# A change to a kernel

A Trainium2 kernel in raw Bass. Each change is traced through the code before it is run; then its result is given, and at the end why.

## The inputs

From the reference program:

~~~python
kernel_name = 'mk_flamingo_gated_d2_seqx_r4_02be8a'
~~~

The reference program's inputs, by name, type and shape:

~~~text
x: float32 [4, 512, 256]
ctx_1024: float32 [4, 64, 256]
g_xattn: float32 [2]
g_ffn: float32 [2]
L0_xattn_Wq: float32 [256, 256]
L0_xattn_Wk: float32 [256, 256]
L0_xattn_Wv: float32 [256, 256]
L0_xattn_Wo: float32 [256, 256]
L0_ffn_gate_w: float32 [8, 256]
L0_ffn_W1: float32 [8, 256, 1024]
L0_ffn_b1: float32 [8, 1024]
L0_ffn_W2: float32 [8, 1024, 256]
L0_ffn_b2: float32 [8, 256]
L0_ffn_sW1: float32 [256, 1024]
L0_ffn_sb1: float32 [1024]
L0_ffn_sW2: float32 [1024, 256]
L0_ffn_sb2: float32 [256]
L1_xattn_Wq: float32 [256, 256]
L1_xattn_bq: float32 [256]
L1_xattn_Wk: float32 [256, 256]
L1_xattn_bk: float32 [256]
L1_xattn_Wv: float32 [256, 256]
L1_xattn_bv: float32 [256]
L1_xattn_ln_gamma: float32 [256]
L1_xattn_ln_beta: float32 [256]
L1_ffn_Wr: float32 [256, 8]
L1_ffn_W1: float32 [8, 256, 1024]
L1_ffn_b1: float32 [8, 1024]
L1_ffn_W2: float32 [8, 1024, 256]
L1_ffn_b2: float32 [8, 256]
~~~

## The kernel

This version passes the check below. Parts that the changes do not touch are left out, as marked.

~~~python
from contextlib import ExitStack
import numpy as np
import concourse.bass as bass
from concourse import mybir
F32 = mybir.dt.float32
F16 = mybir.dt.float16
BF16 = mybir.dt.bfloat16
I32 = mybir.dt.int32
U8 = mybir.dt.uint8
ACT = mybir.ActivationFunctionType
ALU = mybir.AluOpType
AX = mybir.AxisListType.X
P = 128
B, S, D = 4, 512, 256
SC, H, DH = 64, 16, 16
E, F = 8, 1024
T = B * S
TT = T // P
TB = S // P
DC = D // P
FC = F // P
HP = H // 2
SHARED = E
ROUTED = (2 * T + E * (P - 1)) // P
# ... lines 25 to 27 left out
EPS = 1e-5
SLOT = 4 * 2048
SRING = 4
RAW = 2
RAW1 = RAW + 4
def constants():
    p = np.arange(P)
    c = {}
    c["before"] = (p[:, None] < p[None, :]) * 1.0
# ... lines 37 to 43 stand in the diff
    c["full"] = np.broadcast_to(P * np.arange(TT), (P, TT))
# ... lines 45 to 50 stand in the diff
        at += v.shape[1]
# ... lines 52 to 57 stand in the diff
         "L1_xattn_bv", "L1_xattn_ln_gamma", "L1_xattn_ln_beta", "L1_ffn_Wr", "L1_ffn_W1", "L1_ffn_b1",
         "L1_ffn_W2", "L1_ffn_b2"]
def build(nc, a, const, out):
    with ExitStack() as ctx:
        def sb(name, shape, dt):
            return ctx.enter_context(nc.sbuf_tensor(name, shape, dt))
        def sem(name):
            return ctx.enter_context(nc.semaphore(name))
        def dram(name, shape, dt):
            return nc.dram_tensor(name, shape, dt, kind="Internal").ap()
# ... lines 68 to 70 left out
        kv_bias_dram = dram("kv_bias_dram", [P, B * D], F32)
        weights = sb("weights", [P, E + 1, SLOT], F16)
# ... lines 73 to 79 stand in the diff
            return const_early[:, at:at + n] if at < EARLY else const_sb[:, at - EARLY:at - EARLY + n]
        ident = cst("ident")
        ident16 = sb("ident16", [P, P], F16)
        before16 = sb("before16", [P, P], BF16)
        ones16 = sb("ones16", [P, P], BF16)
        gates = sb("gates", [P, 6], F32)
        b1_cols = [sb(f"b1_cols{n}", [P, FC, E + 1 - n], F32) for n in range(2)]
        gate_cols = sb("gate_cols", [P, 2, DC, E], F32)
# ... lines 88 to 95 stand in the diff
        pick = [sb(f"pick{k}", [P, TT, E], F32) for k in range(2)]
# ... lines 97 to 102 stand in the diff
        gather_row = sb("gather_row", [P, ROUTED + 1], I32)
        add_row = sb("add_row", [P, ROUTED + 1], I32)
        gather_now = sb("gather_now", [P, 2], I32)
# ... lines 106 to 114 left out
        x_sb = x_arena[:, :].rearrange("p (t d) -> p t d", t=TT)
# ... lines 116 to 122 left out
        work = sb("work", [P, 4096], F32)
        xln = work[:, 0:2048].rearrange("p (k t d) -> p k t d", k=2, t=TB)
        xlnT = work[:, 2048:4096].rearrange("p (k c s) -> p k c s", k=2, c=DC)
# ... lines 126 to 137 left out
        k_pair = row_arena[:, 2088:3112].bitcast(F16).rearrange("p (l c b m) -> p l c b m", l=2, c=DC, b=B)
        v_pair = row_arena[:, 3112:4136].bitcast(F16).rearrange("p (l b d) -> p l b d", l=2, b=B)
# ... lines 140 to 146 stand in the diff
        q_pair = att[:, 6144:7168].bitcast(F16).rearrange("p (l c s) -> p l c s", l=2, c=DC)
        o_pair = [att[:, at:at + 1024].bitcast(F16).rearrange("p (l c s) -> p l c s", l=2, c=DC) for at in (7168, 5120)]
# ... lines 149 to 156 left out
        ctxT = pre[:, 6144:6656].rearrange("p (c s) -> p c s", c=DC)
        bq_wide = pre[:, 7168:7424].rearrange("p (c m) -> p c m", c=DC)
# ... lines 159 to 165 left out
        from_tile = [w[:, 0:TT * (ROUTED + 2)].rearrange("p (t i) -> p t i", t=TT) for w in scratch]
        tile_hot = [w[:, 704:704 + TT * (ROUTED + 1)].bitcast(F16).rearrange("p (k t i) -> p k t i", k=2, t=TT) for w in scratch]
        row_hot = [w[:, 1408:1408 + TT * P].bitcast(F16).rearrange("p (k t r) -> p k t r", k=2, t=TT) for w in scratch]
        late = row_arena[:, :]
        kvm = late[:, 0:2048].rearrange("p (b c e) -> p b c e", b=B, c=DC)
# ... lines 171 to 182 stand in the diff
        in_const, in_ctx, in_w, in_w1, in_few, in_bias, in_sb2 = (sem(n) for n in ("in_const", "in_ctx", "in_w", "in_w1", "in_few", "in_bias", "in_sb2"))
        in_x = [sem(f"in_x{b}") for b in range(B)]
        in_raw = [sem(f"in_raw{k}") for k in range(RAW + 12)]
        padded = sem("padded")
        pad_ready = sem("pad_ready")
        consts_ready = sem("consts_ready")
        g_ready = sem("g_ready")
        var_ready, rstd_ready = sem("var_ready"), sem("rstd_ready")
        dve_step = sem("dve_step")
        pe_setup, dve_setup, act_setup = sem("pe_setup"), sem("dve_setup"), sem("act_setup")
        kv_stored = sem("kv_stored")
        ln_done, tp_done, xlnT_ready, xlnT_used = sem("ln_done"), sem("tp_done"), sem("xlnT_ready"), sem("xlnT_used")
        x_hi, x_pair_ready = sem("x_hi"), sem("x_pair_ready")
        q_done, q_hi, q_ready = sem("q_done"), sem("q_hi"), sem("q_ready")
# ... lines 197 to 203 stand in the diff
        late_in = sem("late_in")
        logits_done = sem("logits_done")
        diff_ready, sig_ready = sem("diff_ready"), sem("sig_ready")
        picked_ready, count_done, routed = sem("picked_ready"), sem("count_done"), sem("routed")
        rows_hi, rows_lo = sem("rows_hi"), sem("rows_lo")
        x_stored = [[sem(f"x_stored{n}_{b}") for b in range(B)] for n in range(2)]
        s_turned, s_xT_ready, s_up_done, s_gelu_done = sem("s_turned"), sem("s_xT_ready"), sem("s_up_done"), sem("s_gelu_done")
# ... lines 211 to 217 stand in the diff
        out_stored = sem("out_stored")
        def per_layer(name):
            return [sem(f"{name}_{n}") for n in range(2)]
# ... lines 221 to 235 left out
        def split_to(n, u, low):
            e, m, half = unit(n, u)
            if m == 0:
                at = 2048 * low + 1024 * half
                return weights[:, e, at:at + 1024].rearrange("p (g d) -> p g d", d=D)
            at = 4096 + 2048 * half
# ... lines 242 to 244 left out
        AHEAD = 8
        PLACE = 12
# ... lines 247 to 251 left out
        def raw_at(n, u):
# ... lines 253 to 255 left out
            e, at = (PLACE // 4 - 1 + (k - RAW) // 4, (k - RAW) % 4) if n == 0 else (SHARED, k - RAW - AHEAD)
# ... lines 257 to 282 left out
        def tile_loop(eng, n, body):
            assert ROUTED % 2 == 1
            last = body(0, 0, 0, None)
            body(1, 0, 1, last)
            with eng.Fori(0, (ROUTED - 3) // 2) as t:
                last = body(2 * t + 2, t + 1, 0, None)
# ... lines 289 to 297 left out
        ATTENTION_SPLITS = 4 * 4
        def attention_splits(b):
            at = [ATTENTION_SPLITS * i // (2 * B) for i in range(2 * B + 1)]
            return range(at[2 * b], at[2 * b + 1]), range(at[2 * b + 1], at[2 * b + 2])
        def attention1_splits(b):
            first, count = RAW1, unit_count[1] - RAW1
# ... lines 304 to 310 left out
        x_rows = a["x"].rearrange("b s d -> (b s) d")
        def batch_of(rows, b):
# ... lines 313 to 319 stand in the diff
                sp.dma_start(w_in[:, w, :, :], attend0_src(w).rearrange("(c p) i -> p c i", p=P)).then_inc(ready, 16)
            def load_x(b):
                sp.dma_start(x_sb[:, TB * b:TB * b + TB, :], batch_of(x_rows, b)).then_inc(in_x[b], 16)
# ... lines 323 to 329 left out
            sp.dma_start(gate_cols[:, 1, :, :], a["L1_ffn_Wr"].rearrange("(c p) e -> p c e", p=P)).then_inc(in_few, 16)
# ... lines 331 to 334 left out
            sp.dma_start(gates[:, 0:2], a["g_xattn"].partition_broadcast(P)).then_inc(in_bias, 16)
            sp.dma_start(gates[:, 2:4], a["g_ffn"].partition_broadcast(P)).then_inc(in_bias, 16)
            load_x(2)
            load_x(3)
            for w in range(4, 7):
# ... lines 340 to 346 stand in the diff
                    split_done(sp, 0, unit_count[0] - 1)
                elif n == 1 and u < RAW1:
                    sp.wait_ge(s_down_done, B * FC)
# ... lines 350 to 352 left out
                if e == SHARED:
                    src = (a["L0_ffn_sW1"], a["L0_ffn_sW2"])[m]
                else:
                    src = a[f"L{n}_ffn_W{m + 1}"][e, :, :]
                if m == 0:
                    sp.dma_start(raw_at(n, u).rearrange("p g d -> p (g d)"), src[half * P:half * P + P, :]).then_inc(in_raw[raw_no(n, u)], 16)
                else:
# ... lines 360 to 367 stand in the diff
                load_unit(0, u)
# ... lines 369 to 375 left out
            def store_rows(n):
                sp.wait_ge(words_ready, n + 1)
# ... lines 378 to 386 left out
            def load_ahead():
# ... lines 388 to 390 left out
                sp.dma_start(kvm.rearrange("p b c e -> p (b c e)"), kv_dram).then_inc(late_in, 16)
# ... lines 392 to 397 stand in the diff
            for u in range(26, 28):
# ... lines 399 to 420 left out
        def _(pool):
# ... lines 422 to 424 left out
            nc.gpsimd.memset(minus_half[:, :], -0.5).then_inc(consts_ready, 1)
            pool.wait_ge(consts_ready, 4)
# ... lines 427 to 433 stand in the diff
                hi = rows_out[:, TB * b:TB * b + TB, 0:D]
                nc.gpsimd.tensor_tensor(rows_out[:, TB * b:TB * b + TB, D:2 * D], xln[:, s % 2, :, :], hi, ALU.subtract).then_inc(rows_lo, 1)
            def shared_low(m):
                pool.wait_ge(s_hi_done, m + 1)
                nc.gpsimd.tensor_tensor(s_pair[:, m % SRING, 1, :], s_hid[:, m % 2, :], s_pair[:, m % SRING, 0, :], ALU.subtract).then_inc(s_lo_done, 1)
            def ffn_rows(n):
# ... lines 440 to 454 left out
                def add(j, k):
# ... lines 456 to 474 left out
                pool.wait_ge(row_in[1][n], 16 * ((ROUTED + 1) // 2))
            def split(n, u):
                pool.wait_ge(scaled, sum(by_pool(n, v) for v in range(u + 1)))
                nc.gpsimd.tensor_tensor(split_to(n, u, 1), raw_at(n, u), split_to(n, u, 0), ALU.subtract).then_inc(split_lo[1], 1)
            def probs_low(n):
# ... lines 480 to 508 stand in the diff
            expert_at = [pe.alloc_register(f"expert_at{k}") for k in range(2)]
            w1_at = [[[BlockAddress(f"w1_at{f}_{c}_{l}", 2048 * l + 1024 * c + P * f, P, True) for l in range(2)]
                      for c in range(DC)] for f in range(FC)]
            w2_at = [BlockAddress(f"w2_at{f}", 4096 + 2 * D * f, 2 * D, False) for f in range(FC)]
            pe.wait_ge(in_const, 32)
# ... lines 514 to 517 left out
            m.then_inc(pe_setup, 1)
            def weight_turned(i, w):
                for c in range(DC):
                    for o in range(DC):
                        m = nc.tensor.transpose(bank[i][:, c * D + o * P:c * D + o * P + P], w_in[:, w, o, c * P:c * P + P], ident)
                return m
            pe.wait_ge(in_w, 16 * 4)
# ... lines 525 to 530 stand in the diff
                for f in range(FC):
                    at = 128 * n + f * ne
                    nc.tensor.transpose(bank[7][:, at:at + ne], b1_rows[n][0:ne, f * P:f * P + P], ident[0:ne, 0:ne])
            for c in range(DC):
# ... lines 535 to 568 stand in the diff
                return nc.tensor.matmul(out, lhs[1], rhs[0], start=False, stop=last)
# ... lines 570 to 578 left out
            def project(b):
                pe.wait_ge(o_ready, DC * (b + 1))
                for t in range(TB):
# ... lines 582 to 584 left out
                    for c in range(DC):
# ... lines 586 to 592 stand in the diff
                    pe.wait_ge(o_ready, DC * b)
                for o in range(DC):
                    for c in range(DC):
# ... lines 596 to 603 stand in the diff
                        pe.wait_ge(prob_hi, n - 1)
                    c, g = h // 4, 32 * (h % 4)
# ... lines 606 to 616 stand in the diff
                for t in range(TB):
# ... lines 618 to 629 left out
            def second_keys(step):
                if step == 0:
                    for w in range(2):
                        for t in range(2):
                            for c in range(DC):
# ... lines 635 to 641 stand in the diff
                            m = nc.tensor.matmul(s_ps[b % 2][:, (b // 2 * DC + c) * P:(b // 2 * DC + c) * P + P], kv1[r, 0, b // 2, c * P:c * P + P],
# ... lines 643 to 649 stand in the diff
                                at = c * D + e * P
# ... lines 651 to 663 stand in the diff
                m = nc.tensor.matmul(counts, before16[:, :], picked16[:, :, :].rearrange("p t e -> p (t e)"), start=True, stop=False)
# ... lines 665 to 669 left out
            def row_table(n):
                pe.wait_ge(hot_ready, n + 1)
# ... lines 672 to 697 left out
            def shared_down(m):
                b, f = m // FC, m % FC
                pe.wait_ge(s_lo_done, m + 1)
                at = 4096 + 2 * D * f
# ... lines 702 to 734 left out
            def ffn(n):
# ... lines 736 to 802 left out
                down(ROUTED - 1, (ROUTED - 1) % 2, lambda f: None)
            pe.wait_ge(in_w1, 16 * 3)
# ... lines 805 to 828 stand in the diff
            ffn(1)
        @block.scalar
        def _(act):
            act.wait_ge(in_bias, 64)
            nc.scalar.activation(gates[:, 0:4], gates[:, 0:4], ACT.Tanh).then_inc(g_ready, 1)
            act.wait_ge(pe_setup, 2)
            for i in range(2):
                m = nc.scalar.activation(wT[:, i, :, :].rearrange("p c o -> p (c o)"), bank[1 + i][:, :], ACT.Copy)
            m.then_inc(act_setup, 1)
# ... lines 838 to 850 left out
            def rows(s):
                b = s % B
                act.wait_ge(ln_done, s + 1)
                if s >= 8:
                    act.wait_ge(x_updated, 2 * TT)
                nc.scalar.activation(rows_out[:, TB * b:TB * b + TB, 0:D], xln[:, s % 2, :, :], ACT.Copy).then_inc(rows_hi, 1)
            def turn_logits(n, b, rows_too):
                s = 8 * n + 4 + b
                if b > 1:
                    act.wait_ge(xlnT_used, 4 * n + b - 1)
                if b or n == 0:
# ... lines 862 to 875 stand in the diff
                    if n >= 2:
                        act.wait_ge(prob_lo[h % 2], n // 2)
                    nc.scalar.activation(probs[:, n % 2, :], s_ps[h % 2][:, :], ACT.Sigmoid, scale=float(DH) ** -0.5).then_inc(prob_done, 1)
# ... lines 879 to 886 stand in the diff
                for c in range(DC):
# ... lines 888 to 890 left out
                    nc.scalar.activation(o_pair[b % 2][:, 0, c, :], q_ps[c][:, :], ACT.Copy).then_inc(o_hi, 1)
                for u in late_:
# ... lines 893 to 899 stand in the diff
            m.then_inc(act_setup, 1)
            turn_logits(0, 1, False)
            turn_logits(0, 2, True)
            turn_logits(0, 3, True)
            act.wait_ge(pe_setup, 9)
            for b in range(B):
                m = nc.scalar.activation(kvm_out[:, b * 512:b * 512 + 512], bank[2 + b][:, :], ACT.Copy)
            m.then_inc(act_setup, 1)
# ... lines 908 to 966 left out
        def _(dve):
            V = nc.vector
            chain, norms = [0], [0]
            def link(ins):
                chain[0] += 1
                ins.then_inc(dve_step, 1)
                dve.wait_ge(dve_step, chain[0])
            dve.wait_ge(in_const, 32)
            dve.wait_ge(consts_ready, 4)
            V.tensor_copy(row16[:, :], cst("row"))
            V.tensor_copy(ident16[:, :], ident).then_inc(pad_ready, 1)
            link(V.tensor_copy(before16[:, :], cst("before")))
            dve.wait_ge(pe_setup, 1)
            ctx_ps = bank[6][:, :].rearrange("p (c s) -> p c s", c=DC)
            V.tensor_copy(ctxT[:, :, :], ctx_ps).then_inc(dve_setup, 1)
# ... lines 982 to 984 left out
            m.then_inc(dve_setup, 1)
            def weight_pairs():
                dve.wait_ge(act_setup, 2)
                for pair, i in ((wq_pair, 0), (wo_pair, 3)):
# ... lines 989 to 1003 stand in the diff
                        m = V.tensor_scalar(k_pair[:, 0, c, :, SC * j:SC * j + SC], kT[:, c, :, :], cst("kmask")[:, j:j + 1], None, ALU.mult)
                link(m)
                for c in range(DC):
                    for j in range(2):
                        m = V.scalar_tensor_tensor(k_pair[:, 1, c, :, SC * j:SC * j + SC], kT[:, c, :, :], cst("kmask")[:, j:j + 1],
                                                   k_pair[:, 0, c, :, SC * j:SC * j + SC], ALU.mult, ALU.subtract)
                m.then_inc(dve_setup, 1)
            def head_values():
                dve.wait_ge(pe_setup, 5)
# ... lines 1013 to 1017 left out
            def second_keys(step):
# ... lines 1019 to 1025 left out
                elif step == 1:
                    dve.wait_ge(pe_setup, 8)
                    for b in range(B):
                        for c in range(DC):
                            at = (b // 2 * DC + c) * P
                            m = V.tensor_tensor(kv_block[:, b, c, :], s_ps[b % 2][:, at:at + P], cst("kvmask"), ALU.mult)
                    m.then_inc(dve_setup, 1)
                else:
                    dve.wait_ge(pe_setup, 10)
                    V.tensor_copy(kvb_out[:, 0:512], q_ps[0][:, :])
                    V.tensor_copy(kvb_out[:, 512:1024], q_ps[1][:, :]).then_inc(dve_setup, 1)
# ... lines 1037 to 1065 stand in the diff
                    m = V.tensor_tensor(x_pair[:, s, 1, c, :], turn_ps(s)[c][:, :], x_pair[:, s, 0, c, :], ALU.subtract)
                m.then_inc(x_pair_ready, 1)
            def add_attention0(b):
                for t in range(TB):
                    n = TB * b + t
                    dve.wait_ge(proj_done, n + 1)
                    V.scalar_tensor_tensor(x_sb[:, n, :], p_ps[n % 2][:, 0:D], gates[:, 5:6], x_sb[:, n, :], ALU.mult, ALU.add).then_inc(x_updated, 1)
                dve.wait_ge(x_updated, TB * b + TB)
            def attention0(b):
                for c in range(DC):
# ... lines 1076 to 1090 stand in the diff
                    dve.wait_ge(o_hi, DC * b + c + 1)
                    V.tensor_tensor(o_pair[b % 2][:, 1, c, :], q_ps[c][:, :], o_pair[b % 2][:, 0, c, :], ALU.subtract).then_inc(o_ready, 1)
                    if c == 0 and b:
                        add_attention0(b - 1)
            def wide(ap, n):
                return ap.unsqueeze(2).broadcast_to([P, TT, n])
            def pick_experts(n):
                dve.wait_ge(xlnT_used, 4 * (n + 1))
                V.tensor_copy(lg[:, :, :].rearrange("p t e -> p (t e)"), p_ps[0][:, 0:TT * E]).then_inc(logits_done, 1)
# ... lines 1100 to 1111 left out
            def place_rows(n):
# ... lines 1113 to 1125 left out
                link(V.tensor_scalar(base_row[:, :], base_row[:, :], float(P), None, ALU.mult))
                link(V.tensor_tensor(r_a[:, :, :], r_a[:, :, :], base_row[:, :].unsqueeze(1).broadcast_to([P, TT, E]), ALU.add))
                for k in range(2):
# ... lines 1129 to 1142 stand in the diff
                    past = lg[:, 0:m, :]
                    link(V.tensor_tensor(past, cst("tile")[:, first:first + m].unsqueeze(2).broadcast_to([P, m, E]),
# ... lines 1145 to 1148 left out
            def row_tokens(n):
                dve.wait_ge(table_done, n + 1)
# ... lines 1151 to 1180 left out
            def ffn(n):
# ... lines 1182 to 1221 left out
                        result(j - 1, q - (0 if k else 1), 1 - k)
                turned(0, 0)
# ... lines 1224 to 1255 stand in the diff
            row_words_of(0)
            for u in shared_splits(0, FC):
# ... lines 1258 to 1266 left out
            shared_result(2)
            for u in shared_splits(3 * FC, 4 * FC):
# ... lines 1269 to 1304 stand in the diff
            row_tokens(1)
            ffn(1)
def kernel(**inputs):
# ... lines 1308 to 1315 left out
    const = nc.dram_tensor("in_const", CONST.shape, F32, kind="ExternalInput").ap()
# ... lines 1317 to 1320 left out
~~~

## The check

Each version is built for the chip and then run in the instruction-level simulator with its race detector on. The run must end, and the outputs must be finite and agree with the reference within bounds. A version can fail by a data race, a semaphore race, a deadlock, NaN or inf, wrong values, a read of memory that it has not written, or a refusal by the build. The simulator fills memory that was never written with NaN and refuses most reads of bytes that still belong to an earlier tile.

## Change 1, to the kernel above

~~~diff
--- before.py
+++ after.py
@@ -37,7 +37,7 @@
     c["vmask"] = ((np.arange(D)[None, :] // DH) % 2 == (p[:, None] // SC)) * 1.0
     c["kvmask"] = (p[:, None] // DH == p[None, :] // DH) * (float(DH) ** -0.5)
     c["kmask"] = ((p[:, None] // DH) % 2 == np.arange(2)[None, :]) * 1.0
-    c["row"] = np.broadcast_to(np.arange(P) - P, (P, P))
+    c["row"] = np.broadcast_to(np.arange(P), (P, P))
     c["ident"] = np.eye(P)
     c["rev"] = np.broadcast_to(E - np.arange(E), (P, E))
     c["upto"] = np.broadcast_to((np.arange(E)[None, :] <= np.arange(E)[:, None]).reshape(-1), (P, E * E))
@@ -45,6 +45,7 @@
     c["tile"] = np.broadcast_to(np.arange(ROUTED + 2), (P, ROUTED + 2))
     c["token"] = 1 + p[:, None] + P * np.arange(TT)[None, :]
     c["trash"] = 1 + T + p[:, None]
+    c["ones"] = np.ones((P, P))
     at, where = 0, {}
     for k, v in c.items():
         where[k] = (at, v.shape[1])
@@ -52,6 +53,7 @@
     return np.concatenate(list(c.values()), axis=1).astype(np.float32), where
 CONST, WHERE = constants()
 EARLY = WHERE["ident"][0]
+LATE = WHERE["ones"][0]
 NAMES = ["x", "ctx_1024", "g_xattn", "g_ffn", "L0_xattn_Wq", "L0_xattn_Wk", "L0_xattn_Wv", "L0_xattn_Wo",
          "L0_ffn_gate_w", "L0_ffn_W1", "L0_ffn_b1", "L0_ffn_W2", "L0_ffn_b2", "L0_ffn_sW1", "L0_ffn_sb1",
          "L0_ffn_sW2", "L0_ffn_sb2", "L1_xattn_Wq", "L1_xattn_bq", "L1_xattn_Wk", "L1_xattn_bk", "L1_xattn_Wv",
@@ -73,7 +75,7 @@
         weights_at = nc.sbuf_base - 2 * (E + 1) * SLOT
         weight_bytes = weights[:, :, :].rearrange("p e w -> p (e w)").bitcast(U8)
         raw = sb("raw", [P, RAW, 1024], F32)
-        const_sb = sb("const_sb", [P, CONST.shape[1] - EARLY], F32)
+        const_sb = sb("const_sb", [P, LATE - EARLY], F32)
         const_early = weights[:, 4:6, :].rearrange("p e w -> p (e w)").bitcast(F32)[:, 7424:7424 + EARLY]
         def cst(name):
             at, n = WHERE[name]
@@ -88,8 +90,8 @@
         padding_row = sb("padding_row", [P, 2 * D], F16)
         sb2_row = padding_row[:, 0:2 * D].bitcast(F32)
         ln_stats = sb("ln_stats", [P, TB, 6], F32)
-        ln_mv = sb("ln_mv", [P, TB, 2], F32)
-        ln_rstd = sb("ln_rstd", [P, TB], F32)
+        ln_mv = sb("ln_mv", [P, 2, TB, 2], F32)
+        ln_rstd = sb("ln_rstd", [P, 2, TB], F32)
         minus_half = sb("minus_half", [P, TB], F32)
         lg = sb("lg", [P, TT, E], F32)
         r_a = sb("r_a", [P, TT, E], F32)
@@ -97,6 +99,9 @@
         picked16 = sb("picked16", [P, TT + 1, E], BF16)
         top = [sb(f"top{k}", [P, TT], F32) for k in range(2)]
         order = [sb(f"order{k}", [P, TT], F32) for k in range(2)]
+        r_b = r_a[:, :, :].rearrange("p t e -> p (t e)")
+        place_i, row_i = (r_b[:, at:at + 2 * TT].bitcast(I32).rearrange("p (k t) -> p k t", k=2) for at in (0, 2 * TT))
+        row_at, tile_at = (r_b[:, at:at + TT].bitcast(F16).rearrange("p (k t) -> p k t", k=2) for at in (4 * TT, 5 * TT))
         gate_w = [sb(f"gate_w{k}", [P, TT], F32) for k in range(2)]
         place = [sb(f"place{k}", [P, TT], F32) for k in range(2)]
         row16 = sb("row16", [P, P], F16)
@@ -140,7 +145,7 @@
         x_pair = work[:, :].bitcast(F16).rearrange("p (b l c s) -> p b l c s", b=B, l=2, c=DC)
         att = weights[:, 6:8, :].rearrange("p e w -> p (e w)").bitcast(F32)
         prob_pair = att[:, 0:4096].bitcast(F16).rearrange("p (h l s) -> p h l s", h=HP, l=2)
-        xln0 = att[:, 0:2048].rearrange("p (k t d) -> p k t d", k=2, t=TB)
+        xln0 = work[:, 2048:4096].rearrange("p (k t d) -> p k t d", k=2, t=TB)
         wq_pair = att[:, 4096:4608].bitcast(F16).rearrange("p (l c o) -> p l c o", l=2, c=DC)
         wo_pair = att[:, 4608:5120].bitcast(F16).rearrange("p (l c o) -> p l c o", l=2, c=DC)
         wT = att[:, 5120:6144].rearrange("p (w c o) -> p w c o", w=2, c=DC)
@@ -171,12 +176,15 @@
         kvb = late[:, 2048:3072].rearrange("p (b d) -> p b d", b=B)
         gamma = late[:, 3072:3328]
         beta = late[:, 3328:3584]
+        ones_row = late[0:1, 3584:3584 + P]
         bank = [ctx.enter_context(nc.psum_tensor(f"bank{i}", [P, 512], F32)) for i in range(8)]
         tp_ps, q_ps, s_ps, p_ps = bank[0:2], bank[2:4], bank[4:6], bank[6:8]
         xT_ps = [bank[k][:, 0:256].bitcast(F16) for k in range(2)]
         h_ps = [bank[2:4], bank[4:6]]
         def turn_ps(s):
-            return s_ps if s in (0, 2) else tp_ps
+            return s_ps if s == 0 else tp_ps
+        def normed(s):
+            return xln0[:, s, :, :] if s < 2 else xln[:, s % 2, :, :]
         y_ps = bank[6:8]
         s_h_ps, s_y_ps = bank[0:2], bank[2:6]
         s_xT_ps = bank[6][:, :].bitcast(F16).rearrange("p (c r) -> p c r", c=2 * DC)
@@ -197,7 +205,7 @@
         score_done, prob_done, prob_hi = sem("score_done"), sem("prob_done"), sem("prob_hi")
         prob_lo = [sem(f"prob_lo{k}") for k in range(2)]
         o_done, o_hi, o_ready = sem("o_done"), sem("o_hi"), sem("o_ready")
-        attended = sem("attended")
+        attended, beta_ready, beta_added = sem("attended"), sem("beta_ready"), sem("beta_added")
         proj_done, x_updated = sem("proj_done"), sem("x_updated")
         split_hi, scaled = sem("split_hi"), sem("scaled")
         split_lo = [sem(f"split_lo{k}") for k in range(2)]
@@ -211,7 +219,7 @@
         s_hi_done, s_down_done = sem("s_hi_done"), sem("s_down_done")
         s_lo_done = sem("s_lo_done")
         s_biased, s_added = sem("s_biased"), sem("s_added")
-        words_ready, hot_ready, table_done = sem("words_ready"), sem("hot_ready"), sem("table_done")
+        words_ready, hot_ready, table_done = (sem(n) for n in ("words_ready", "hot_ready", "table_done"))
         rows_stored = [sem(f"rows_stored{n}") for n in range(2)]
         b2_in = [sem(f"b2_in{n}") for n in range(2)]
         x_back = [sem(f"x_back{b}") for b in range(B)]
@@ -313,7 +321,7 @@
             return rows[b * S:(b + 1) * S, :].rearrange("(t p) d -> p t d", p=P)
         @block.sync
         def _(sp):
-            sp.dma_start(const_sb[:, :], const[:, EARLY:]).then_inc(in_const, 16)
+            sp.dma_start(const_sb[:, :], const[:, EARLY:LATE]).then_inc(in_const, 16)
             sp.dma_start(const_early, const[:, 0:EARLY]).then_inc(in_const, 16)
             sp.dma_start(ctx_in[:, :, :], a["ctx_1024"].rearrange("b s d -> (b s) d").rearrange("(t p) d -> p t d", p=P)).then_inc(in_ctx, 16)
             def load_w(w, ready):
@@ -340,7 +348,7 @@
                 load_w(w, in_w1)
             def load_unit(n, u):
                 if n == 0 and 4 <= u < AHEAD:
-                    sp.wait_ge(pe_setup, 3)
+                    sp.wait_ge(pe_setup, 4)
                 if n == 0 and u >= AHEAD + RAW:
                     split_done(sp, 0, u - RAW)
                 if n == 1 and u < RAW:
@@ -360,8 +368,8 @@
                     sp.dma_start(raw_at(n, u), src[half * F // 2:(half + 1) * F // 2, :].rearrange("(f p) d -> p f d", p=P))\
                       .then_inc(in_raw[raw_no(n, u)], 16)
             def store_kv():
-                sp.wait_ge(act_setup, 4)
-                sp.wait_ge(dve_setup, 9)
+                sp.wait_ge(act_setup, 5)
+                sp.wait_ge(dve_setup, 8)
                 sp.dma_start(kv_dram, kvm_out).then_inc(kv_stored, 16)
                 sp.dma_start(kv_bias_dram, kvb_out).then_inc(kv_stored, 16)
             for u in range(AHEAD + RAW):
@@ -392,6 +400,7 @@
                 sp.dma_start(kvb.rearrange("p b d -> p (b d)"), kv_bias_dram).then_inc(late_in, 16)
                 sp.dma_start(gamma, a["L1_xattn_ln_gamma"].partition_broadcast(P)).then_inc(late_in, 16)
                 sp.dma_start(beta, a["L1_xattn_ln_beta"].partition_broadcast(P)).then_inc(late_in, 16)
+                sp.dma_start(ones_row, const[0:1, LATE:LATE + P]).then_inc(late_in, 16)
                 for u in range(RAW1):
                     load_unit(1, u)
             store_rows(0)
@@ -427,7 +436,7 @@
             def reciprocal_roots(first, count):
                 for i in range(first, first + count):
                     pool.wait_ge(var_ready, i + 1)
-                    nc.gpsimd.tensor_tensor(ln_rstd[:, :], ln_rstd[:, :], minus_half[:, :], ALU.pow).then_inc(rstd_ready, 1)
+                    nc.gpsimd.tensor_tensor(ln_rstd[:, i % 2, :], ln_rstd[:, i % 2, :], minus_half[:, :], ALU.pow).then_inc(rstd_ready, 1)
             def rows(s):
                 b = s % B
                 pool.wait_ge(rows_hi, s // 8 * B + b + 1)
@@ -480,29 +489,37 @@
                 pool.wait_ge(prob_hi, n + 1)
                 h = n % HP
                 nc.gpsimd.tensor_tensor(prob_pair[:, h, 1, :], probs[:, n % 2, :], prob_pair[:, h, 0, :], ALU.subtract).then_inc(prob_lo[1], 1)
-            reciprocal_roots(0, B)
+            reciprocal_roots(0, 2)
             for b in range(B):
+                reciprocal_roots(b + 2, 1)
                 for h in range(1, HP, 2):
                     probs_low(HP * b + h)
                 if b >= 2:
-                    reciprocal_roots(b + 2, 1)
                     rows(b + 2)
-            for s in range(6, 8):
-                reciprocal_roots(s, 1)
-                rows(s)
+            reciprocal_roots(6, 2)
+            rows(6)
+            rows(7)
             for m in range(B * FC):
                 shared_low(m)
             ffn_rows(0)
+            pool.wait_ge(beta_ready, 1)
+            roots = 2 * B
+            reciprocal_roots(roots, 2)
             for b in range(B):
-                reciprocal_roots(2 * B + 2 * b, 2)
+                pool.wait_ge(ln_done, 9 + b)
+                nc.gpsimd.tensor_tensor(x_sb[:, TB * b:TB * b + TB, :], x_sb[:, TB * b:TB * b + TB, :],
+                                        beta.unsqueeze(1).broadcast_to([P, TB, D]), ALU.add).then_inc(beta_added, 1)
+                reciprocal_roots(roots + 2 + 2 * b if b < 2 else roots + 4 + b, 1)
                 for u in attention1_splits(b):
                     if by_pool(1, u):
                         split(1, u)
-            reciprocal_roots(4 * B, 1)
+                if b < 2:
+                    reciprocal_roots(roots + 3 + 2 * b, 1)
+            reciprocal_roots(4 * B, 2)
             for s in range(12, 16):
                 rows(s)
-                if s < 15:
-                    reciprocal_roots(s + B + 1, 1)
+                if s < 14:
+                    reciprocal_roots(s + 6, 1)
             ffn_rows(1)
         @block.tensor
         def _(pe):
@@ -525,6 +542,23 @@
             for w in range(4):
                 m = weight_turned(w, w)
             m.then_inc(pe_setup, 1)
+            def transposed(s):
+                pe.wait_ge(ln_done, s + 1)
+                if 2 <= s <= 4:
+                    pe.wait_ge(x_pair_ready, s)
+                elif s > 4:
+                    pe.wait_ge(xlnT_ready, s - 4)
+                for c in range(DC):
+                    for t in range(TB):
+                        m = nc.tensor.transpose(turn_ps(s)[c][:, t * P:t * P + P], normed(s)[:, t, c * P:c * P + P], ident)
+                m.then_inc(tp_done, 1)
+            transposed(0)
+            pe.wait_ge(act_setup, 1)
+            pe.wait_ge(dve_setup, 1)
+            for o in range(DC):
+                for c in range(DC):
+                    m = nc.tensor.matmul(bank[1][:, o * D:o * D + D], wT[:, 0, c, o * P:o * P + P], ctxT[:, c, :], start=c == 0, stop=c == DC - 1)
+            m.then_inc(pe_setup, 1)
             pe.wait_ge(in_few, 16 * 6)
             for n in range(2):
                 ne = E + 1 - n
@@ -535,34 +569,12 @@
                 m = nc.tensor.transpose(bank[7][:, 256 + c * E:256 + c * E + E], gate_rows[:, c * P:c * P + P], ident[0:E, 0:E])
             m = nc.tensor.transpose(bank[7][:, 256 + DC * E:256 + DC * E + DC], bq_rows, ident[0:DC, 0:DC])
             m.then_inc(pe_setup, 1)
-            def transposed(s):
-                pe.wait_ge(ln_done, s + 1)
-                if s == 4:
-                    pe.wait_ge(x_pair_ready, B)
-                elif s > 4:
-                    pe.wait_ge(xlnT_ready, s - 4)
-                src = xln0 if s < B else xln
-                for c in range(DC):
-                    for t in range(TB):
-                        m = nc.tensor.transpose(turn_ps(s)[c][:, t * P:t * P + P], src[:, s % 2, t, c * P:c * P + P], ident)
-                m.then_inc(tp_done, 1)
-            transposed(0)
-            pe.wait_ge(act_setup, 1)
-            pe.wait_ge(dve_setup, 1)
-            for o in range(DC):
-                for c in range(DC):
-                    m = nc.tensor.matmul(bank[1][:, o * D:o * D + D], wT[:, 0, c, o * P:o * P + P], ctxT[:, c, :], start=c == 0, stop=c == DC - 1)
-            m.then_inc(pe_setup, 1)
-            pe.wait_ge(dve_setup, 4)
+            pe.wait_ge(act_setup, 3)
+            pe.wait_ge(dve_setup, 2)
             for b in range(B):
                 for c in range(DC):
                     m = nc.tensor.matmul(bank[6 + b // 2][:, b % 2 * D:b % 2 * D + D], ctxT2[:, c, b, :], wT[:, 1, c, :], start=c == 0, stop=c == DC - 1)
             m.then_inc(pe_setup, 1)
-            pe.wait_ge(dve_setup, 5)
-            transposed(1)
-            for s in range(2, B):
-                pe.wait_ge(x_pair_ready, s - 1)
-                transposed(s)
             def product_of_pairs(out, lhs, rhs, first, last):
                 nc.tensor.matmul(out, lhs[0], rhs[0], start=first, stop=False)
                 nc.tensor.matmul(out, lhs[0], rhs[1], start=False, stop=False)
@@ -586,7 +598,7 @@
                         m = product_of_pairs(p_ps[n % 2][:, 0:D], [o_pair[b % 2][:, l, c, t * P:t * P + P] for l in range(2)],
                                              [wo_pair[:, l, c, :] for l in range(2)], c == 0, c == DC - 1)
                     m.then_inc(proj_done, 1)
-            pe.wait_ge(dve_setup, 6)
+            pe.wait_ge(dve_setup, 3)
             for b in range(B):
                 pe.wait_ge(x_pair_ready, b + 1)
                 if b:
@@ -596,8 +608,10 @@
                         m = product_of_pairs(q_ps[o][:, :], [wq_pair[:, l, c, o * P:o * P + P] for l in range(2)],
                                              [x_pair[:, b, l, c, :] for l in range(2)], c == 0, c == DC - 1)
                 m.then_inc(q_done, 1)
+                if b == 0:
+                    pe.wait_ge(dve_setup, 4)
+                transposed(b + 1)
                 pe.wait_ge(q_ready, b + 1)
-                pe.wait_ge(x_pair_ready, B - 1)
                 for h in range(HP):
                     n = HP * b + h
                     if n >= 2:
@@ -606,11 +620,12 @@
                     m = product_of_pairs(s_ps[h % 2][:, :], [k_pair[g:g + 32, l, c, b, :] for l in range(2)],
                                          [q_pair[g:g + 32, l, c, :] for l in range(2)], True, True)
                     m.then_inc(score_done, 1)
+                if b == 0:
+                    pe.wait_ge(dve_setup, 5)
                 values(b, 0)
                 if b:
                     project(b - 1)
                 values(b, 1)
-            transposed(4)
             project(B - 1)
             def logits(n, s):
                 pe.wait_ge(xlnT_ready, s - 3)
@@ -635,7 +650,7 @@
                                 m = nc.tensor.matmul(q_ps[w][:, t * D:t * D + D], ctxT[:, c, t * P:t * P + P], wT1[:, w, c, :], start=c == 0, stop=c == DC - 1)
                     m.then_inc(pe_setup, 1)
                 elif step == 1:
-                    pe.wait_ge(dve_setup, 7)
+                    pe.wait_ge(dve_setup, 6)
                     for b in range(B):
                         r = slice(SC * (b % 2), SC * (b % 2) + SC)
                         for c in range(DC):
@@ -643,7 +658,7 @@
                                                  kv1[r, 1, b // 2, c * P:c * P + P], start=True, stop=True)
                     m.then_inc(pe_setup, 1)
                 elif step == 2:
-                    pe.wait_ge(dve_setup, 8)
+                    pe.wait_ge(dve_setup, 7)
                     for b in range(B):
                         for c in range(DC):
                             for e in range(DC):
@@ -651,13 +666,13 @@
                                 m = nc.tensor.matmul(bank[2 + b][:, at:at + P], w_in[:, 4, e, c * P:c * P + P], kv_block[:, b, e, :], start=True, stop=True)
                     m.then_inc(pe_setup, 1)
                 else:
-                    pe.wait_ge(act_setup, 4)
+                    pe.wait_ge(act_setup, 5)
                     for b in range(B):
                         for e in range(DC):
                             at = b % 2 * D + e * P
                             m = nc.tensor.matmul(q_ps[b // 2][:, at:at + P], bq_wide[:, e, :], kv_block[:, b, e, :], start=True, stop=True)
                     m.then_inc(pe_setup, 1)
-                    pe.wait_ge(dve_setup, 9)
+                    pe.wait_ge(dve_setup, 8)
             def router_counts(n):
                 pe.wait_ge(picked_ready, n + 1)
                 counts = p_ps[1][:, 0:(TT + 1) * E]
@@ -805,24 +820,28 @@
             for w in range(2):
                 m = weight_turned(4 + w, 5 + w)
             m.then_inc(pe_setup, 1)
-            pe.wait_ge(act_setup, 3)
+            pe.wait_ge(act_setup, 4)
             router_logits(0, second_keys)
             shared_expert()
             ffn(0)
-            pe.wait_ge(late_in, 64)
+            pe.wait_ge(late_in, 80)
             pe.wait_ge(y_read[0], ROUTED)
             transposed(8)
             for b in range(B):
                 s = 8 + b
+                if b < B - 1:
+                    transposed(s + 1)
                 pe.wait_ge(xlnT_ready, s - 3)
                 for t in range(TB):
                     i = TB * b + t
                     if i >= 2:
                         pe.wait_ge(attended, i - 1)
+                    o = p_ps[i % 2][:, 0:D]
+                    nc.tensor.matmul(o, ones_row, kvb[0:1, b, :], start=True, stop=False)
                     for c in range(DC):
-                        m = nc.tensor.matmul(p_ps[i % 2][:, 0:D], xlnT[:, s % 2, c, t * P:t * P + P], kvm[:, b, c, :], start=c == 0, stop=c == DC - 1)
+                        m = nc.tensor.matmul(o, xlnT[:, s % 2, c, t * P:t * P + P], kvm[:, b, c, :], start=False, stop=c == DC - 1)
                     m.then_inc(proj_done, 1)
-                transposed(s + 1)
+            transposed(12)
             router_logits(1, lambda b: None)
             router_counts(1)
             row_table(1)
@@ -862,14 +881,25 @@
                     read_out(s)
                 if rows_too:
                     rows(s)
-            for s in range(B):
+            def x_high(s):
                 act.wait_ge(tp_done, s + 1)
                 for c in range(DC):
                     nc.scalar.activation(x_pair[:, s, 0, c, :], turn_ps(s)[c][:, :], ACT.Copy).then_inc(x_hi, 1)
+            x_high(0)
+            act.wait_ge(pe_setup, 4)
+            for n in range(2):
+                ne = E + 1 - n
+                nc.scalar.activation(b1_cols[n][:, :, :].rearrange("p f e -> p (f e)"), bank[7][:, 128 * n:128 * n + FC * ne], ACT.Copy)
+            nc.scalar.activation(bq_wide[:, :, :], bank[7][:, 256 + DC * E:256 + DC * E + DC].unsqueeze(2).broadcast_to([P, DC, P]), ACT.Copy)
+            nc.scalar.activation(gate_cols[:, 0, :, :].rearrange("p c e -> p (c e)"), bank[7][:, 256:256 + DC * E], ACT.Copy).then_inc(act_setup, 1)
             for b in range(B):
                 act.wait_ge(q_done, b + 1)
                 for c in range(DC):
                     nc.scalar.activation(q_pair[:, 0, c, :], q_ps[c][:, :], ACT.Copy, scale=1.0 / W_SCALE).then_inc(q_hi, 1)
+                if b < B - 1:
+                    x_high(b + 1)
+                else:
+                    turn_logits(0, 0, False)
                 for h in range(HP):
                     n = HP * b + h
                     act.wait_ge(score_done, n + 1)
@@ -879,8 +909,6 @@
                     if b and h % 4 == 0:
                         act.wait_ge(o_done, DC * (b - 1) + h // 4 + 1)
                     nc.scalar.activation(prob_pair[:, h, 0, :], s_ps[h % 2][:, :], ACT.Sigmoid, scale=float(DH) ** -0.5).then_inc(prob_hi, 1)
-                if b == 0:
-                    act.wait_ge(pe_setup, 3)
                 early, late_ = attention_splits(b)
                 for u in early:
                     split(0, u)
@@ -893,7 +921,6 @@
                     split(0, u)
                 if b >= 2:
                     rows(b + 2)
-            turn_logits(0, 0, False)
             act.wait_ge(pe_setup, 6)
             for w in range(2):
                 m = nc.scalar.activation(wT1[:, w, :, :].rearrange("p c o -> p (c o)"), s_ps[w][:, :], ACT.Copy)
@@ -989,15 +1016,8 @@
                     m = V.scalar_tensor_tensor(pair[:, 1, :, :].rearrange("p c o -> p (c o)"), bank[i][:, :], W_SCALE,
                                                pair[:, 0, :, :].rearrange("p c o -> p (c o)"), ALU.mult, ALU.subtract)
                 m.then_inc(dve_setup, 1)
-            def biases_by_feature():
+            def keys():
                 dve.wait_ge(pe_setup, 3)
-                for n in range(2):
-                    ne = E + 1 - n
-                    V.tensor_copy(b1_cols[n][:, :, :].rearrange("p f e -> p (f e)"), bank[7][:, 128 * n:128 * n + FC * ne])
-                V.tensor_copy(bq_wide[:, :, :], bank[7][:, 256 + DC * E:256 + DC * E + DC].unsqueeze(2).broadcast_to([P, DC, P]))
-                V.tensor_copy(gate_cols[:, 0, :, :].rearrange("p c e -> p (c e)"), bank[7][:, 256:256 + DC * E]).then_inc(dve_setup, 1)
-            def keys():
-                dve.wait_ge(pe_setup, 4)
                 kT = bank[1][:, :].rearrange("p (c b s) -> p c b s", c=DC, b=B)
                 for c in range(DC):
                     for j in range(2):
@@ -1037,29 +1057,39 @@
             def split(n, u):
                 dve.wait_ge(split_hi, unit_no(n, u) + 1)
                 V.scalar_tensor_tensor(split_to(n, u, 1), raw_at(n, u), W_SCALE, split_to(n, u, 0), ALU.mult, ALU.subtract).then_inc(split_lo[0], 1)
-            def normalise(src, dst):
+            def moments(src):
+                k = norms[0] % 2
+                norms[0] += 1
                 for t in range(TB):
                     m = V.bn_stats(ln_stats[:, t, :], src[:, t, :])
                 link(m)
                 for t in range(TB):
-                    m = V.bn_aggr(ln_mv[:, t, :], ln_stats[:, t, :])
+                    m = V.bn_aggr(ln_mv[:, k, t, :], ln_stats[:, t, :])
                 link(m)
-                V.tensor_scalar(ln_rstd[:, :], ln_mv[:, :, 1], EPS, None, ALU.add).then_inc(var_ready, 1)
-                norms[0] += 1
-                dve.wait_ge(rstd_ready, norms[0])
+                V.tensor_scalar(ln_rstd[:, k, :], ln_mv[:, k, :, 1], EPS, None, ALU.add).then_inc(var_ready, 1)
+                return norms[0]
+            def normalise(src, dst, number):
+                k = (number - 1) % 2
+                dve.wait_ge(rstd_ready, number)
                 for t in range(TB):
-                    m = V.tensor_scalar(dst[:, t, :], src[:, t, :], ln_mv[:, t, 0:1], ln_rstd[:, t:t + 1], ALU.subtract, ALU.mult)
+                    m = V.tensor_scalar(dst[:, t, :], src[:, t, :], ln_mv[:, k, t, 0:1], ln_rstd[:, k, t:t + 1], ALU.subtract, ALU.mult)
                 return m
             def batch(b):
                 return x_sb[:, TB * b:TB * b + TB, :]
-            def layer_norm(s):
-                if s in (4, 5):
-                    dve.wait_ge(q_done, s - 3)
-                elif s >= 2:
+            def norm_begin(s):
+                if s < B:
+                    dve.wait_ge(in_x[s], 16)
+                return moments(batch(s % B))
+            def norm_end(s, number):
+                if s in (2, 3):
+                    dve.wait_ge(q_done, s - 1)
+                elif s >= 4:
                     dve.wait_ge(tp_done, s - 1)
                 if s % 8 >= 6:
                     dve.wait_ge(rows_lo, s // 8 * B + s % 8 - 5)
-                normalise(batch(s % B), (xln0 if s < B else xln)[:, s % 2, :, :]).then_inc(ln_done, 1)
+                normalise(batch(s % B), normed(s), number).then_inc(ln_done, 1)
+            def layer_norm(s):
+                norm_end(s, norm_begin(s))
             def x_low(s):
                 for c in range(DC):
                     dve.wait_ge(x_hi, DC * s + c + 1)
@@ -1076,15 +1106,17 @@
                     dve.wait_ge(q_hi, DC * b + c + 1)
                     m = V.scalar_tensor_tensor(q_pair[:, 1, c, :], q_ps[c][:, :], 1.0 / W_SCALE, q_pair[:, 0, c, :], ALU.mult, ALU.subtract)
                 m.then_inc(q_ready, 1)
+                number = norm_begin(b + 2)
                 for h in range(0, HP, 2):
                     n = HP * b + h
                     dve.wait_ge(prob_hi, n + 1)
                     V.tensor_tensor(prob_pair[:, h, 1, :], probs[:, n % 2, :], prob_pair[:, h, 0, :], ALU.subtract).then_inc(prob_lo[0], 1)
+                    if h == 2 and b < B - 1:
+                        x_low(b + 1)
+                norm_end(b + 2, number)
                 if b:
                     for u in attention_splits(b - 1)[1]:
                         split(0, u)
-                if b >= 2:
-                    layer_norm(b + 2)
                 for u in attention_splits(b)[0]:
                     split(0, u)
                 for c in range(DC):
@@ -1129,14 +1161,16 @@
                     link(V.tensor_tensor(lg[:, :, :], pick[k][:, :, :], r_a[:, :, :], ALU.mult))
                     link(V.reduce_sum(place[k][:, :], lg[:, :, :], AX))
                 for k in range(2):
-                    tiles_of = from_tile[n][:, :, :]
-                    link(V.tensor_scalar(top[1][:, :], place[k][:, :], 1.0 / P, None, ALU.mult))
-                    link(V.tensor_tensor(tiles_of, wide(top[1][:, :], ROUTED + 2), cst("tile").unsqueeze(1).broadcast_to([P, TT, ROUTED + 2]), ALU.is_ge))
-                    link(V.reduce_sum(top[1][:, :], tiles_of, AX))
-                    link(V.scalar_tensor_tensor(place[k][:, :], top[1][:, :], -float(P), place[k][:, :], ALU.mult, ALU.add))
-                    link(V.tensor_tensor(tiles_of[:, :, 0:ROUTED + 1], tiles_of[:, :, 0:ROUTED + 1], tiles_of[:, :, 1:ROUTED + 2], ALU.subtract))
-                    link(V.tensor_tensor(tile_hot[n][:, k, :, :], tiles_of[:, :, 0:ROUTED + 1], wide(cst("token"), ROUTED + 1), ALU.mult))
-                    m = V.tensor_tensor(row_hot[n][:, k, :, :], row16[:, :].unsqueeze(1).broadcast_to([P, TT, P]), wide(place[k][:, :], P), ALU.is_equal)
+                    link(V.tensor_copy(place_i[:, k, :], place[k][:, :]))
+                link(V.tensor_scalar(row_i[:, :, :], place_i[:, :, :], P - 1, None, ALU.bitwise_and))
+                link(V.tensor_copy(row_at[:, :, :], row_i[:, :, :]))
+                link(V.tensor_scalar(row_i[:, :, :], place_i[:, :, :], P.bit_length() - 1, None, ALU.arith_shift_right))
+                link(V.tensor_copy(tile_at[:, :, :], row_i[:, :, :]))
+                for k in range(2):
+                    link(V.tensor_tensor(from_tile[n][:, :, 0:ROUTED + 1], cst("tile")[:, 0:ROUTED + 1].unsqueeze(1).broadcast_to([P, TT, ROUTED + 1]),
+                                         wide(tile_at[:, k, :], ROUTED + 1), ALU.is_equal))
+                    link(V.tensor_tensor(tile_hot[n][:, k, :, :], from_tile[n][:, :, 0:ROUTED + 1], wide(cst("token"), ROUTED + 1), ALU.mult))
+                    m = V.tensor_tensor(row_hot[n][:, k, :, :], row16[:, :].unsqueeze(1).broadcast_to([P, TT, P]), wide(row_at[:, k, :], P), ALU.is_equal)
                 m.then_inc(hot_ready, 1)
                 for first in range(0, ROUTED, TT):
                     m = min(TT, ROUTED - first)
@@ -1224,32 +1258,27 @@
                 pick_weight(0, 0)
                 tile_loop(dve, n, body)
                 result(ROUTED - 1, (ROUTED - 1) // 2, (ROUTED - 1) % 2)
-            def first_norm(b):
-                dve.wait_ge(in_x[b], 16)
-                layer_norm(b)
-            first_norm(0)
+            first = norm_begin(0)
             weight_pairs()
-            biases_by_feature()
-            first_norm(1)
+            norm_end(0, first)
+            second = norm_begin(1)
             x_low(0)
             keys()
+            norm_end(1, second)
             head_values()
-            first_norm(2)
-            x_low(1)
-            first_norm(3)
-            x_low(2)
-            x_low(3)
             dve.wait_ge(g_ready, 1)
             link(V.tensor_scalar(gates[:, 4:5], gates[:, 2:3], 1.0 / W_SCALE, None, ALU.mult))
             link(V.tensor_scalar(gates[:, 5:6], gates[:, 0:1], 1.0 / W_SCALE, None, ALU.mult))
             for b in range(B):
                 attention0(b)
+            third = norm_begin(6)
             add_attention0(B - 1)
-            layer_norm(6)
+            last = norm_begin(7)
+            norm_end(6, third)
             second_keys(0)
             for u in attention_splits(B - 1)[1]:
                 split(0, u)
-            layer_norm(7)
+            norm_end(7, last)
             second_keys(1)
             pick_experts(0)
             second_keys(2)
@@ -1269,36 +1298,45 @@
                 split(0, u)
             shared_result(3)
             ffn(0)
-            dve.wait_ge(late_in, 64)
+            dve.wait_ge(late_in, 80)
             link(V.tensor_scalar(gamma, gamma, gates[:, 1:2], None, ALU.mult))
-            link(V.tensor_scalar(beta, beta, gates[:, 1:2], None, ALU.mult))
-            def add_attention1(b):
-                s = 8 + b
-                dve.wait_ge(tp_done, s + 1)
-                u = xln[:, s % 2, :, :]
-                link(V.tensor_tensor(u, u, kvb[:, b, :].unsqueeze(1).broadcast_to([P, TB, D]), ALU.add))
+            V.tensor_scalar(beta, beta, gates[:, 1:2], None, ALU.mult).then_inc(beta_ready, 1)
+            def sums1(b):
+                u = normed(8 + b)
+                dve.wait_ge(tp_done, 9 + b)
                 for t in range(TB):
                     i = TB * b + t
                     dve.wait_ge(proj_done, TT + i + 1)
-                    m = V.tensor_tensor(u[:, t, :], p_ps[i % 2][:, 0:D], u[:, t, :], ALU.add)
-                    m.then_inc(attended, 1)
+                    V.tensor_tensor(u[:, t, :], p_ps[i % 2][:, 0:D], u[:, t, :], ALU.add).then_inc(attended, 1)
                 dve.wait_ge(attended, TB * (b + 1))
-                link(normalise(u, u))
+                return moments(u)
+            def add_attention1(b, number):
+                u = normed(8 + b)
+                link(normalise(u, u, number))
                 link(V.tensor_tensor(u, u, gamma.unsqueeze(1).broadcast_to([P, TB, D]), ALU.mult))
-                link(V.tensor_tensor(u, u, beta.unsqueeze(1).broadcast_to([P, TB, D]), ALU.add))
+                dve.wait_ge(beta_added, b + 1)
                 V.tensor_tensor(batch(b), batch(b), u, ALU.add).then_inc(x_updated, TB)
                 dve.wait_ge(x_updated, TT + TB * (b + 1))
+            def second_norm(b):
+                dve.wait_ge(x_back[b], 16)
+                layer_norm(8 + b)
             for u in range(RAW1):
                 split(1, u)
+            second_norm(0)
+            second_norm(1)
             for b in range(B):
-                dve.wait_ge(x_back[b], 16)
-                layer_norm(8 + b)
-                add_attention1(b)
+                number = sums1(b)
                 for u in attention1_splits(b):
                     if not by_pool(1, u):
                         split(1, u)
+                add_attention1(b, number)
+                if b < 2:
+                    second_norm(b + 2)
+            numbers = [norm_begin(12), norm_begin(13)]
             for s in range(12, 16):
-                layer_norm(s)
+                norm_end(s, numbers[s - 12])
+                if s < 14:
+                    numbers.append(norm_begin(s + 2))
             pick_experts(1)
             row_words_of(1)
             place_rows(1)
~~~

### Trace

1. The hunks, in order.
- Constants: `row` becomes 0..127, `ones` is appended, `LATE` ends the loaded part, and `const_sb` stops there.
- `ln_mv` and `ln_rstd` gain two slots.
- `place_i`, `row_i`, `row_at`, `tile_at` alias `r_a`.
- `xln0` moves from `att` to `work[2048:4096]`; `normed`, `turn_ps` and `ones_row` are set.
- Semaphores `beta_ready` and `beta_added` are new.
- Sync: setup thresholds change and a fifth `late_in` load is added.
- Pool: the root order changes and beta is added to x.
- PE: transposes and key products move; a K=1 bias matmul is added.
- ACT: takes the bias copies, `x_high`, and an earlier `turn_logits(0,0)`.
- DVE: norms are split into begin and end, row placement uses integers, and layer 1 is reordered.

2. Setup counts. PE `pe_setup` becomes 1 context, 2 weights, 3 keys, 4 bias transposes, 5 values, with later values unchanged. `keys` waits 3, ACT's bias copies wait 4, `head_values` waits 5, and `load_unit` waits 4. These match. DVE loses the `biases_by_feature` increment, so `dve_setup` is 1, 2 (context), 3 `weight_pairs`, 4 keys, 5 `head_values`, 6 to 8 second keys. PE waits 2, 3, 4, 5, 6, 7, 8 and `store_kv` waits 8. ACT gains one: 3 biases, 4 `wT1`, 5 `kvm_out`; PE waits 3, 4, 5. All agree.

3. Does the setup cycle? ACT gives `act_setup` 2, DVE runs `weight_pairs` and `norm_end(0)` with Pool root 0, PE runs `transposed(0)`, then keys (3) and biases (4). ACT does `x_high(0)`, waits 4, and gives `act_setup` 3. PE's value product then writes banks 6 and 7, after DVE's bank-6 reads (count 2) and ACT's bank-7 reads. DVE `keys` needs only 3. No cycle. Every bias copy is a PSUM read by ACT into SBUF fp32, which is legal. PE readers of `gate_cols` and `bq_wide` follow its wait on 3.

4. Could the bias rows be overwritten, now that `keys` and `x_high(0)` can precede their transposes? Their location is left out. The gate for units 4..7 moves with those transposes, from 3 to 4, which fits rows lying in the unit area rather than in `work` or `k_pair`. The printed lines show no overlap.

5. `work` in words: `x_pair[b]` is 1024b to 1024b+1024. `xln0[0]` and `xln0[1]` lie on `x_pair[2]` and `[3]`; `xln[0]` and `xln[1]` on `x_pair[0]` and `[1]`.
- `norm_end(2)` writes over `x_pair[0]` after `q_done` 1; `norm_end(3)` over `x_pair[1]` after `q_done` 2.
- `x_high(2)` overwrites `xln0[0]` after `tp_done` 3, and `x_high(3)` overwrites `xln0[1]` after 4; PE completes matmuls in program order, so transposes 0 and 1 have read.
- `norm_end(4)` waits `tp_done` 3, and 5 waits 4.
- `turn_logits(0,0)` writes `xlnT[0]` over `x_pair[2]` after ACT has passed `q_done` 4.
Closed.

6. PSUM for transposes: s=0 uses banks 4 and 5, later ones banks 0 and 1. Bank 1 held the keys, and `transposed(1)` follows `dve_setup` 4; bank 0 was read by `weight_pairs` (3). For s=2,3,4 the wait on `x_pair_ready` s means `x_low(s-1)` has read the banks, and it follows ACT's copy. Score 0 uses bank 4 after `x_pair_ready` 1. Values wait `dve_setup` 5 at b=0.

7. Attention trips.
- b=0: PE q, `transposed(1)`, then `q_ready`; ACT q high, `x_high(1)`, probabilities; DVE q low, begin 2, low halves, `x_low(1)` after h=2, `norm_end(2)`. Pool serves root 2 before `probs_low(1)`, and begin 2 precedes every probability wait on DVE.
- b=2: begin 4 reads batch 0, updated in `attention0(1)`. Pool `rows(4)` follows ACT `rows(4)`, which needs `ln_done` 5, already issued.
- b=3: `transposed(4)` needs `x_pair_ready` 4 from b=2's `x_low(3)`. Begin 6 reads batch 2, updated in this trip.
- Afterwards `add_attention0(3)` precedes begin 7; `norm_end(6)` needs `rows_lo` 1 and `norm_end(7)` needs 2, both given before or independently of them. Pool's roots 6 and 7 precede `rows(6)`, and begin 7 precedes `norm_end(6)`.
No cycle.

8. Norm slots: numbers alternate 0 and 1, with at most two outstanding. Begin 14 (index 18, slot 0) follows `norm_end(12)` (index 16). Pool's order from 8 is 8, 9, 10, 11, 12, 13, 14, 15, 16, 17, 18, 19. DVE's order is n8, n9, sums 0, n10, sums 1, n11, sums 2, sums 3, n12 to n15: twenty in all. They match one for one.

9. Layer 1 deadlock? PE runs `transposed(8)`, `transposed(9)`, product 0, `transposed(10)`. The last needs `ln_done` 11, hence `add_attention1(0)`, which needs product 0, root 10 and `beta_added` 1; all precede it. Root 11 follows Pool's batch-0 splits, whose ACT side is left out but whose order is not tied to root 11 by any printed line. Batch 2 adds `transposed(11)`; batch 3 adds none, and `transposed(12)` follows. `norm_end(14)` waits `rows_lo` 5, given by `rows(12)` before Pool's root 18, and begin 14 needs only `norm_end(12)`.

10. Is `xlnT` overwritten early? A later ACT read of transpose 10 targets slot 0; `tp_done` 11 follows product 0 in PE order. Transpose 11 follows product 1 likewise. Closed. `sums1` overwrites `xln` only after `tp_done` 9+b.

11. Pool's beta add: `pool.wait_ge(ln_done, 9 + b)` puts it after the normalise that read batch b and after `x_back`. DVE's final add waits `beta_added` b+1. `beta_ready` orders the scaled beta. Both operands are SBUF, legal for Pool. Beta commutes with the residual add, and the norm was taken of x without it.

12. Bias matmul: `ones_row` is [1,128] and `kvb[0:1,b,:]` is [1,256], both fp32, K=1. `start=True` opens the bank, and the two products accumulate with `start=False`. `bq_wide` is broadcast along M, so every `kvb` row is equal and row 0 serves. Five loads give 80. Words 3584 to 3712 lie inside `row_arena`, which reaches at least 4136; other users of them, and the waits in `load_ahead`, are left out. The bank is reused after `attended`.

13. Row placement: the previous form gave floor(place/128) as tile and place minus 128(floor+1) as row, against `row` from -128. The new form gives `& 127` and `>> 7` (128 has bit length 8) against 0..127, the same hot positions. Values stay below 4992. Int32 bitwise operations act on raw bits, as the Trainium skill's page on DVE scalar operands and raw-bit mode states. The aliases occupy words 0:32, 32:64, 64:80, 80:96 of 128, written after the last printed read of `r_a`, with a `link` on each step that writes one. A later read of `r_a` in the left-out tail cannot be settled.

14. The tensors' sizes grow by 48 bytes, and two semaphores are added; neither total can be formed.

15. Weighing: no printed fault is found. The riskiest new access is `xln0` over `x_pair[2]` and `[3]`, closed by `x_high` waiting `tp_done` s+1. The remaining doubt is the hidden placement of bias rows, `ones_row`'s neighbours, and whether `x_back[1]` is loaded without needing later splits. A pass is forecast.

Verdict before the run: it passes the check (chance of passing: 82 in 100).

### Result

The version passed the check.

## Why change 1 passed

A near version deadlocked:

~~~text
DeadlockException: Deadlock detected!
simulate(): machine quiescent with 33 timeline(s) still parked — deadlock:
  core 0 I-262: parked on SemWait { wait: SyncWait { sync_type: semaphore, id: 161, ant_name: Some("split_lo1"), wait_mode: sem_ge_imm, wait_value: Some(10), wait_reg: None }, receive_overhead_ns: 0 }
  core 0 I-2750: parked on SemWait { wait: SyncWait { sync_type: semaphore, id: 136, ant_name: Some("ln_done"), wait_mode: sem_ge_imm, wait_value: Some(13), wait_reg: None }, receive_overhead_ns: 12 }
[cut]
~~~

From that version to this one:

~~~diff
--- before.py
+++ after.py
@@ -830,5 +830,6 @@
             for b in range(B):
                 s = 8 + b
-                transposed(s + 1)
+                if b < B - 1:
+                    transposed(s + 1)
                 pe.wait_ge(xlnT_ready, s - 3)
                 for t in range(TB):
@@ -841,4 +842,5 @@
                         m = nc.tensor.matmul(o, xlnT[:, s % 2, c, t * P:t * P + P], kvm[:, b, c, :], start=False, stop=c == DC - 1)
                     m.then_inc(proj_done, 1)
+            transposed(12)
             router_logits(1, lambda b: None)
             router_counts(1)
~~~

The layer 1 loop on PE is where this could most easily have broken. The change moves `transposed(s + 1)` ahead of product b, and at b = 3 that call would be `transposed(12)`, which waits for `ln_done` 13.

The thirteenth increment comes from `norm_end(12)`. DVE reaches it only after `sums1(3)` and `add_attention1(3)`. `sums1(3)` waits `proj_done` up to TT + 16 = 32, and PE issues those products after the transpose. PE waits for DVE and DVE for PE; this rule comes from the code.

`if b < B - 1:` and the later `transposed(12)` keep product 3 first. The other early transposes are safe: `transposed(10)` needs `add_attention1(0)`, hence product 0, and `transposed(11)` needs product 1; both are already issued. The kernel before the change was safe because its `transposed(s + 1)` stood after product b.

The near version's message shows I-2750 parked on `ln_done` 13, which fits `pe.wait_ge(ln_done, s + 1)` with s = 12; the printed part names no engine, and ACT's `rows` would wait for the same count at s = 12. I-262, parked on `split_lo1` 10, is likely a follower: Pool waits at root 15 for the `var_ready` of `sums1(3)`, so its batch 3 splits never run. The cut part of the message is not needed for the cycle.

On a chip. No chip run of this version is shown, and a pass in the simulator leaves that open.

The trace in hindsight. Step 9 decided it: "batch 3 adds none, and `transposed(12)` follows" is the protecting order, though the step does not say that `ln_done` 13 depends on product 3, and step 15 ranks the `xln0` overlap as riskiest instead.

Step 8 is false in "n12 to n15: twenty in all": the listed order holds twelve norms, indices 8 to 19; twenty counts the eight of layer 0 too. Its one-for-one match stands.

Step 4 guessed where the bias rows lie. Steps 9, 12 and 13 rested on left-out lines for the splits, other users of `row_arena`, and later reads of `r_a`; step 15 added `x_back[1]`. The pass settles these doubts for the simulator's run only, and the space total left open in step 14 as well.

To carry over. When a software-pipelined prefetch is moved ahead of the work in its loop, trace the last trip separately: check whether what it fetches depends on that same trip's work, issued later on the same queue.
